# A change to a kernel

A Trainium2 kernel in raw Bass. Each change is traced through the code before it is run; then its result is given, and at the end why.

## The inputs

From the reference program:

~~~python
kernel_name = 'mk_adj_preln_d1_adj_r2_b2a7dd'
_drawn_inputs = setup_inputs
def setup_inputs(seed: int=0):
    np.random.seed(seed)
    _w = jnp.asarray
    def _rec_inputs():
        import jax
        import jax.numpy as jnp
        _gk = jax.random.key(seed)
        x = 7.22e-05 + 1 * jax.random.normal(jax.random.fold_in(_gk, 1), (4096, 512), jnp.float32)
        _a = jax.random.bernoulli(jax.random.fold_in(_gk, 2), 0.00195312, (4096, 4096))
        _a = jnp.logical_or(_a, jnp.swapaxes(_a, -1, -2))
        _a = jnp.logical_or(_a, jnp.eye(4096, dtype=bool))
        _af = _a.astype(jnp.float32)
        adj = _af
        return (x, adj)
    x, adj = _rec_inputs()
    def _L0_gnn_setup():
        import jax, jax.numpy as jnp
        import numpy as np
        N = 4096
        D = 512
        key = jax.random.key(seed)
        ks = jax.random.split(key, 13)
        w_scale = 1.0 / np.sqrt(D)
        inp = {'query': jax.random.normal(ks[0], (N, D), dtype=jnp.float32), 'key': jax.random.normal(ks[1], (N, D), dtype=jnp.float32), 'value': jax.random.normal(ks[2], (N, D), dtype=jnp.float32), 'adj_matrix': jax.random.randint(ks[3], (N, N), 0, 2).astype(jnp.float32), 'Wq': jax.random.normal(ks[4], (D, D), dtype=jnp.float32) * w_scale, 'bq': jax.random.normal(ks[5], (D,), dtype=jnp.float32) * 0.01, 'Wk': jax.random.normal(ks[6], (D, D), dtype=jnp.float32) * w_scale, 'bk': jax.random.normal(ks[7], (D,), dtype=jnp.float32) * 0.01, 'Wv': jax.random.normal(ks[8], (D, D), dtype=jnp.float32) * w_scale, 'bv': jax.random.normal(ks[9], (D,), dtype=jnp.float32) * 0.01, 'Wm': jax.random.normal(ks[10], (D, D), dtype=jnp.float32) * w_scale, 'bm': jax.random.normal(ks[11], (D,), dtype=jnp.float32) * 0.01}
        return inp
    _L0_gnn_all = _L0_gnn_setup()
    _L0_gnn_in = {k: v for k, v in _L0_gnn_all.items() if k in ('key', 'value', 'Wq', 'bq', 'Wk', 'bk', 'Wv', 'bv', 'Wm', 'bm')}
    del _L0_gnn_all
    return {'x': x, 'adj': adj, 'L0_gnn_key': _L0_gnn_in['key'], 'L0_gnn_value': _L0_gnn_in['value'], 'L0_gnn_Wq': _L0_gnn_in['Wq'], 'L0_gnn_bq': _L0_gnn_in['bq'], 'L0_gnn_Wk': _L0_gnn_in['Wk'], 'L0_gnn_bk': _L0_gnn_in['bk'], 'L0_gnn_Wv': _L0_gnn_in['Wv'], 'L0_gnn_bv': _L0_gnn_in['bv'], 'L0_gnn_Wm': _L0_gnn_in['Wm'], 'L0_gnn_bm': _L0_gnn_in['bm']}
def setup_inputs(seed=0):
    import zlib
    import numpy as np
    out = dict(_drawn_inputs(seed))
    spreads = {}
    factors = {'L0_gnn_bq': 64.0, 'L0_gnn_bk': 64.0, 'L0_gnn_bv': 6.089, 'L0_gnn_bm': 5.69}
    for name, (base, spread) in spreads.items():
        noise = np.random.default_rng([zlib.crc32(name.encode()), seed]).standard_normal(out[name].shape)
        drawn = base * np.exp(spread * noise) if base else spread * noise
        out[name] = jnp.asarray(drawn.astype(out[name].dtype))
    for name, factor in factors.items():
        out[name] = (out[name] * factor).astype(out[name].dtype)
    return out
~~~

## The kernel

This version passes the check below. Parts that the changes do not touch are left out, as marked.

~~~python
import concourse.bass as bass
from concourse import mybir
from contextlib import ExitStack
def adjacency_attention(nc, x, adj, key, value, Wq, bq, Wk, bk, Wv, bv, Wm, bm, out):
    fp32 = mybir.dt.float32
    fp16 = mybir.dt.float16
    bf16 = mybir.dt.bfloat16
    i32 = mybir.dt.int32
    ALU = mybir.AluOpType
    ACT = mybir.ActivationFunctionType
    X = mybir.AxisListType.X
    ABSMAX = bass.bass_isa.ReduceOp.absmax
# ... lines 13 to 16 left out
    CW = 512
    CM = CW // P
    NC = M // CW
    NB = N // P
    STEPS = NB * NC
    PASS = 2 * NC
    NPASS = STEPS // PASS
    LAG_P = 9
    LAG_V = 11
    NPAIR = NC // 2
# ... lines 27 to 35 left out
    with ctx:
        def sb(name, shape, dt=fp32):
            return ctx.enter_context(nc.sbuf_tensor(name, shape, dt))
        def sem(name):
            return ctx.enter_context(nc.semaphore(name))
# ... lines 41 to 50 left out
        qT = sb("qT", [P, 2, 2, ND, P], fp16)
        pT = sb("pT", [P, 2, 2, CM, P], fp16)
# ... lines 53 to 62 left out
        tb = early[:, :].bitcast(fp16).rearrange("p (h n) -> p h n", h=2)
        def small_of(name, table, kept):
            at = sum(list(table.values())[:list(table).index(name)]) + (P if kept is early else 0)
# ... lines 66 to 70 left out
        UNITS = [(5, 4), (7, 6)]
        FACTORS = [(w, f) for w in range(len(UNITS)) for f in ("B11", "B21", "B22", "T1", "T2", "T3", "T4")]
        kt = nc.dram_tensor("key_factors", [len(FACTORS), P, 4 * CW], fp16, kind="Internal")
        kst = sb("kst", [P, 7, NPAIR])
        fixed = sb("fixed", [P, 8])
        mhalf, half, hscale, eps, ounit, qk = [fixed[:, k:k + 1] for k in (0, 1, 3, 4, 5, 6)]
        halves, ones, one = fixed[:, 1:3], fixed[:, 7:8], fixed[0:1, 7:8]
        rs = sb("rs", [P, 2, 4, NPAIR])
        unit = sb("unit", [P, 2, NPAIR])
# ... lines 80 to 84 left out
        S = [bank("S0"), bank("S1")]
        R = ctx.enter_context(nc.psum_tensor("R", [P, 4, 512], fp32))
        W, O, M0 = [R[:, 0, :], bank("W1")], [R[:, 1, :], R[:, 2, :]], R[:, 3, :]
# ... lines 88 to 99 left out
        wrow, once = W[1], W[1][:, 0:1]
# ... lines 101 to 105 left out
        RING = [W[0], O[0], O[1], M0]
        ROUND = {0: [W[0], O[0], O[1], S[0]], 1: [W[0], O[0], O[1], S[0]], 2: [W[0], O[0], O[1], S[1]]}
        B_BANKS = [M1, W[0], O[1], M0]
        def bank_of(n):
            if FILLS[n] == "B":
                return B_BANKS[n - FILLS.index("B")]
# ... lines 112 to 115 left out
        def last_in_bank(n):
            return max((k for k in range(n) if bank_of(k) is bank_of(n)), default=None)
# ... lines 118 to 125 left out
        def v_tiles(s, half):
# ... lines 127 to 130 left out
            return range(a, middle) if half == 0 else range(middle, b)
        HS = 512.0
        def k_stage(g):
            return Kbuf[:, g * 2048:(g + 1) * 2048].rearrange("p (j d) -> p j d", j=CM)
        def k_pair(g, half, s, n=1):
            at = (g * 2 + half) * ND * CW + s * CW
            return Kbuf[:, :].bitcast(fp16)[:, at:at + n * CW]
        V_PARTS = [(g * CM, CM) for g in range(NC - 1)] + [(M // P - 4, 2), (M // P - 2, 1), (M // P - 1, 1)]
# ... lines 139 to 145 left out
        def v_pair(j, half):
            at = (2 * j + half) * D
# ... lines 148 to 150 left out
        UNIT, NU, MAKE_STEP, FIRST = 4, len(UNITS), 19, 4
        RING_Q, MIX_Q = (4, 5, 6), 7
        def group_at(i, j):
            if isinstance(i, int) and i + j // PASS <= 0:
                return j % NC
            return (FIRST_ORDER if j % PASS < NC else SECOND_ORDER)[j % NC]
        def probs_group_at(i, j):
            return group_at(i, j) if isinstance(i, int) and i + j // PASS <= 0 or j % PASS < NC else SECOND_PROBS[j % NC]
# ... lines 159 to 163 left out
            at = UNIT * 2 * ND * CW + (q * 4 + h * 2 + s) * CW
            return Kbuf[:, :].bitcast(fp16)[:, at:at + CW]
        def ring_slot(q):
            at = UNIT * 2 * ND * CW + q * 4 * CW
            return Kbuf[:, :].bitcast(fp16)[:, at:at + 4 * CW]
        def z_slot(p, g):
            return Zbuf[:, p, g * CW:(g + 1) * CW]
        SUM_U, SUM_W = [z_slot(1, one) for one, _ in UNITS], [z_slot(1, two) for _, two in UNITS]
        FULLS = [z_slot(0, 4), z_slot(0, 5)]
        mixes = Zbuf[:, 0, (NC - 2) * CW:NC * CW]
        qS = ring_slot(MIX_Q).rearrange("p (h s n) -> p h s n", h=2, s=2 * ND)
# ... lines 175 to 181 stand in the diff
            return {"A": W[1], "VB": O[0]}.get(what, M1)
        def blk(ap, s):
            return ap[:, s * P:(s + 1) * P]
        w_in = [sem(f"w_in{k}") for k in range(ND)]
        m_in, wv_in, bm_in = sem("m_in"), sem("wv_in"), sem("bm_in")
        b_in = sem("b_in")
        k_in = [sem(f"k_in{g}") for g in range(NC)]
        v_in = [sem(f"v_in{g}") for g in range(len(V_PARTS))]
        x_in = sem("x_in")
        x2_in = sem("x2_in")
        adj_in = [sem(f"adj_in{s}") for s in range(ADJ_SLOTS)]
# ... lines 193 to 236 left out
        scores_done = sem("scores_done")
# ... lines 238 to 245 left out
        pT_spare = [sem(f"pT_spare{s}") for s in range(2)]
        last_row, last_T, last_hi, last_lo = sem("last_row"), sem("last_T"), sem("last_hi"), sem("last_lo")
        p_hi = sem("p_hi")
        p_lo = sem("p_lo")
        pv_done = sem("pv_done")
        split_seen, slot_seen = sem("split_seen"), sem("slot_seen")
        rsum_ready = sem("rsum_ready")
        outp_done = sem("outp_done")
        xr_ready = sem("xr_ready")
        res_ready = sem("res_ready")
        kb_stored, kt_stored = sem("kb_stored"), sem("kt_stored")
# ... lines 257 to 263 stand in the diff
        def wait(eng, s, v):
            if not (isinstance(v, int) and v <= 0):
                eng.wait_ge(s, v)
        class Step:
            def __init__(self, i, j):
                self.t, self.j, self.c, self.p = PASS * i + j, j, j % NC, (j // NC) % 2
                self.b = 2 * i + j // NC
                fixed = isinstance(i, int)
                t, b = (self.t, self.b) if fixed else (PASS + j, 2 + j // NC)
                late = fixed and i > 0
                self.has_scores = not late or t < STEPS
                self.has_max = t >= 1 and (not late or t - 1 < STEPS)
                self.has_P = t >= LAG_P and (not late or t - LAG_P < STEPS)
# ... lines 277 to 283 stand in the diff
                        return None
                    n = self.b + (3 if self.c >= 5 else 2)
                    return n if not late or n <= NB else None
                self.stats = row_at(0, self.c == 5)
                self.halves_h = row_at(1, self.c == 6)
                self.turned = row_at(2, self.c == 7)
                self.projected = row_at(3, self.c == 7)
                self.scaled = row_at(4, j in (0, NC + 4))
                self.halves_q = row_at(5, j in (0, NC + 1))
                self.has_next = not late or b + 1 < NB
                self.has_exp = b >= 1 and (not late or b - 1 < NB)
                self.has_out = b >= 2 and (not late or b - 2 < NB)
                self.more_adj = not late or t + ADJ_SLOTS < STEPS
                self.more_x = self.halves_q is not None and (not late or self.halves_q < NB)
                self.pair = NPAIR * 2 * i + (j - LAG_P) // 2
                self.p_turn = PASS // 2 * i + (j - LAG_P + 1) // 2
                self.p_before = PASS // 2 * i + (j - LAG_P) // 2
                self.v_turn = PASS // 2 * i + (j - LAG_V) // 2
                self.g = group_at(i, j)
                self.in_slot = NC * (j // NC) + (self.g if fixed and i == 1 else (FIRST_ORDER, SECOND_PROBS)[j // NC].index(self.g))
                self.strassen = self.has_scores and (not fixed or i >= FIRST - 1)
                self.unit, self.w = None, 0
                if self.strassen and UNIT <= j < NC:
                    self.w, self.unit = (j - UNIT) // 2, (j - UNIT) % 2
                elif self.strassen and j >= NC and j % 2 == 0:
                    self.w, self.unit = (j - NC) // 4, 2 + (j - NC) // 2 % 2
                self.nth = i - (FIRST - 1)
                self.prefetch = self.strassen and (not fixed or i < NPASS - 1)
                self.making = self.t - MAKE_STEP if fixed and MAKE_STEP - 1 <= self.t < MAKE_STEP + 2 * len(PIECES) else None
                self.adj_n = (PASS // ADJ_SLOTS) * i + j // ADJ_SLOTS
# ... lines 314 to 327 left out
        def slot_of(u, turn):
            if spare(u):
                return adjb[:, turn, :].bitcast(fp16).rearrange("p (h m n) -> p h m n", h=2, m=CM)
# ... lines 331 to 338 left out
        def rows_p(s):
            if spare(s.t - LAG_P):
                return qT[:, (s.j - LAG_P) % 2, :, :, :].rearrange("p h s n -> p h (s n)")
            return osb[:, :].bitcast(fp16).rearrange("p (h n) -> p h n", h=2) if second(s) else ph[:, :, :]
        def run(engine, step):
            for i in range(FIRST):
                for j in range(PASS):
                    step(Step(i, j))
            with engine.Fori(FIRST, NPASS - 1) as i:
                for j in range(PASS):
                    step(Step(i, j))
            for j in range(PASS):
# ... lines 351 to 355 left out
        def _(sp):
# ... lines 357 to 359 left out
            kv = key.rearrange("(g j p) d -> g p j d", p=P, j=CM)
# ... lines 361 to 371 left out
            def load_factor(what, q):
                sp.dma_start(ring_slot(q), kt[FACTORS.index(what), :, :]).then_inc(kr_in[q] if q in kr_in else kept_in, 16)
# ... lines 374 to 390 left out
            def step(s):
                rows = row[:, :, :].rearrange("p h d -> p (h d)")
                if s.turned is not None and not (isinstance(s.t, int) and s.t < PASS):
                    h_T(s)
                if s.strassen and s.j == 5:
                    wait(sp, scores_done, s.t)
                    load_factor((1, "B21"), 4)
                if s.strassen and s.j == 6:
                    wait(sp, unit_mm, 6 * s.nth + 3)
                    load_factor((1, "T1"), 5)
                    wait(sp, scores_done, s.t)
                    load_factor((1, "B22"), 6)
                if s.strassen and s.j == 7:
                    sp.wait_ge(kt_stored, 16 * 2 * len(PIECES))
                    wait(sp, scores_done, s.t)
                    load_factor((0, "T3"), 4)
                if s.strassen and s.j == 8:
                    wait(sp, scores_done, s.t)
                    load_factor((1, "T3"), 6)
                if s.strassen and s.j == 9:
                    wait(sp, scores_done, s.t)
# ... lines 412 to 416 left out
                if s.turned is not None and isinstance(s.t, int) and s.t < PASS:
                    h_T(s)
                if s.has_P:
                    u = s.j - LAG_P
                    wait(sp, p_lo, s.t - LAG_P + 1)
                    sp.sem_inc(split_seen, 1)
                    turn = s.t - LAG_P
                    if not isinstance(s.t, int) or turn < STEPS - NC:
                        wait(sp, pv_done, s.t - LAG_P - 1)
                    elif turn >= STEPS - NC + 2:
                        wait(sp, pv_done, turn - 3)
                    sp.sem_inc(slot_seen, 1)
# ... lines 429 to 434 stand in the diff
                    if s.has_next:
                        wait(sp, qp_done, s.b + 2)
                        sp.sem_inc(slot_seen, 1)
                    sp.dma_start_transpose(ho[:, :, :, :].rearrange("p h s n -> p (h s) n"), rows).then_inc(o_in, 16)
                if s.halves_q is not None:
                    wait(sp, q_split, s.halves_q - 1)
                    sp.sem_inc(split_seen, 1)
                    wait(sp, scores_done, NC * (s.halves_q - 2))
                    sp.sem_inc(slot_seen, 1)
                    sp.dma_start_transpose(qT[:, 1 - s.p, :, :, :].rearrange("p h s n -> p (h s) n"), rows).then_inc(q_in, 16)
# ... lines 445 to 449 left out
                    if first_out:
                        in_pairs(sp, M // P - 2)
                    wait(sp, stored, 16 * o)
                    sp.dma_start(xr[:, :], x[bass.ds(o * P, P), :]).then_inc(x2_in, 16)
                if isinstance(s.t, int) and s.t < len(V_LOADS):
                    load_values(V_LOADS[s.t])
                if s.making is not None:
                    if s.making in (1, 3, 5, 7, 9, 11):
                        w, k = divmod(s.making // 2, 3)
                        factor, g, at = (("B11", UNITS[w][0], 0), ("B21", UNITS[w][0], 2), ("B22", UNITS[w][1], 2))[k]
# ... lines 460 to 470 stand in the diff
                    if k == 0:
                        sp.wait_ge(kb_stored, 16 * 3 * NU)
                        sp.wait_ge(x_step, chain_before(8))
                        sp.wait_ge(scores_done, 43)
                    sp.wait_ge(kt_stored, 16 * (28 if k == 3 else 16))
                    load_factor(kept[k], k)
                if isinstance(s.t, int) and s.t in (49, 50, 51):
                    if s.t == 49:
                        sp.wait_ge(x_step, chain_before(16))
                        sp.wait_ge(scores_done, 47)
                    load_factor((0, ("B21", "T1", "B22")[s.t - 49]), RING_Q[s.t - 49])
                if s.strassen and s.j == 7:
                    wait(sp, unit_mm, 6 * s.nth + 6)
                    load_factor((0, "T4"), 5)
                if s.prefetch and s.j in (13, 14, 15):
                    wait(sp, scores_done, s.t)
# ... lines 487 to 499 left out
        def _(pool):
# ... lines 501 to 505 left out
            def identity(nth):
                pool.memset(ident[:, :], 0.0).then_inc(ident_ready, 1)
                pool.wait_ge(ident_ready, 2 * nth - 1)
# ... lines 509 to 511 left out
            def rstd_of(n):
                wait(pool, stats_ready, n)
                nc.gpsimd.tensor_tensor(rstd[:, 0:1], mv[:, 1:2], eps[:, :], ALU.add).then_inc(var_ready, 1)
# ... lines 515 to 519 left out
            def weighted_sum(total, term, weights, k, bias, done):
# ... lines 521 to 524 left out
                else:
# ... lines 526 to 529 left out
                    last = nc.gpsimd.tensor_tensor(total, total, term, ALU.add)
# ... lines 531 to 541 left out
            def root_of(what):
                pool.wait_ge(wide_done, TOPS[what])
                nc.gpsimd.tensor_tensor(gmax[0:1, 5:6], gmax[0:1, 2:3] if what == "VB" else gmax[0:1, 6:7], half[0:1, :], ALU.pow)\
                    .then_inc(top_ready, 1)
            def first_row_units(k):
# ... lines 547 to 549 left out
                nc.gpsimd.tensor_scalar(unit[:, 0, k:k + 1], kst[:, 5, k:k + 1], qfirst[:, 2:3], None, ALU.mult)
# ... lines 551 to 563 left out
            def row_mixes(i):
                nth = i - (FIRST - 1)
                wait(pool, q_in, 16 * (2 * i + 1))
                wait(pool, p_lo, PASS * (i - 1) + NC)
                for p, full in enumerate(FULLS):
                    hi, lo = [qT[:, p, h, :, :].rearrange("p s n -> p (s n)") for h in range(2)]
                    nc.gpsimd.tensor_tensor(full, hi, lo, ALU.add).then_inc(s_steps, 1)
                s1, s2, s3, s4 = [mixes[:, k * 256:(k + 1) * 256] for k in range(4)]
                a11, a12, a21, a22 = [full[:, k:k + 256] for full in FULLS for k in (0, 256)]
                wait(pool, s_steps, 4 * nth + 2)
                nc.gpsimd.tensor_tensor(s1, a21, a22, ALU.add).then_inc(s_steps, 1)
                nc.gpsimd.tensor_tensor(s3, a11, a21, ALU.subtract)
                wait(pool, s_steps, 4 * nth + 3)
                nc.gpsimd.tensor_tensor(s2, s1, a11, ALU.subtract).then_inc(s_steps, 1)
                wait(pool, s_steps, 4 * nth + 4)
                nc.gpsimd.tensor_tensor(s4, a12, s2, ALU.subtract).then_inc(s_made, 1)
            def step(s):
                if s.stats is not None and isinstance(s.t, int) and s.t < NC:
# ... lines 582 to 603 left out
                for half in range(2):
                    for j in v_tiles(s, half):
# ... lines 606 to 609 left out
                if s.stats is not None and not (isinstance(s.t, int) and s.t < NC):
# ... lines 611 to 613 left out
                if isinstance(s.t, int) and s.t == STEPS - PASS:
                    pool.wait_ge(kt_stored, 16 * 2 * len(PIECES))
                    identity(2)
                if s.c == 2 and s.has_out:
# ... lines 618 to 620 left out
                    nc.gpsimd.tensor_tensor(xr[:, :], xr[:, :], obias[:, :], ALU.add).then_inc(xr_ready, 1)
            run(pool, step)
        @block.tensor
        def _(pe):
# ... lines 625 to 649 left out
            def flat_max(what, part, cols):
# ... lines 651 to 654 left out
                for c in range(cols):
                    last = nc.tensor.matmul(M1[0:1, c * P:(c + 1) * P], part[:, c:c + 1], ident[:, :], start=True, stop=True)
# ... lines 657 to 665 left out
            def bank_of_next():
                before = last_in_bank(fill)
                if before is not None:
                    by_act = read_by_act(before)
                    pe.wait_ge(start_act if by_act else start_dve, reads(before, by_act))
                elif bank_of(fill) is S[1]:
# ... lines 672 to 708 left out
            def sum_over_partitions(ps, part):
                return nc.tensor.matmul(ps, ones.to_broadcast([P, P]), part, start=True, stop=True)
# ... lines 711 to 715 left out
            def transpose_key(g):
                pe.wait_ge(k_in[g], 16)
                for s in range(ND):
                    ps = bank_of_next()
                    for m in range(CM):
                        last = nc.tensor.transpose(blk(ps, m), k_stage(g)[:, m, s * P:(s + 1) * P], ident[:, :])
                    filled(last)
            def unread(n):
                for _ in range(n):
                    nc.tensor.matmul(S[1][:, 0:P], ident[:, :], ident[:, :], start=True, stop=True)
# ... lines 726 to 744 left out
            sum_over_partitions(S[1][:, :], sum_q).then_inc(aside_mm, 1)
# ... lines 746 to 765 left out
            def unit_product(ps, lhs, q, start):
                for f in range(2):
                    last = split_product(ps[:, :], [lhs[:, h, f, :] for h in range(2)], [ring(q, h, f) for h in range(2)],
                                         start and f == 0, f == 1, added=not start)
                return last
            def step(s):
                if s.has_scores:
# ... lines 773 to 777 left out
                        pe.wait_ge(start_dve, reads(last_fill(s.t), False))
                    if s.unit is None:
                        wait(pe, z1_ready, s.t - 1)
                        for f in range(ND):
                            last = split_product(S[s.j % 2][:, :], [qT[:, s.p, h, f, :] for h in range(2)],
                                                 [k_pair(s.g, h, f) for h in range(2)], f == 0, f == ND - 1)
                        last.then_inc(scores_done, 1)
                    elif s.unit == 0:
                        wait(pe, z1_ready, s.t - 1)
                        pe.wait_ge(kept_in, 16 * 4)
                        unit_product(S[s.j % 2], qT[:, 0, :, 0:2, :], 2 * s.w, True).then_inc(unit_mm, 1)
# ... lines 789 to 797 stand in the diff
                        unit_product(S[s.j % 2], qS[:, :, 0:2, :], 5, True).then_inc(unit_mm, 1)
                    elif s.unit == 2:
                        if s.w == 0:
                            wait(pe, kr_in[4], 64 * s.nth + 48)
                        else:
                            wait(pe, z1_ready, s.t - 1)
                            wait(pe, kr_in[6], 48 * s.nth + 48)
                        unit_product((W[0], S[0])[s.w], qS[:, :, 4:6, :], (4, 6)[s.w], True).then_inc(scores_done, 1)
                    else:
                        wait(pe, z1_ready, s.t - 1)
                        if s.w == 0:
                            wait(pe, kr_in[5], 48 * s.nth + 48)
                        else:
                            wait(pe, kr_in[4], 64 * s.nth + 64)
                        unit_product((W[0], S[0])[s.w], qT[:, 1, :, 2:4, :], (5, 4)[s.w], False).then_inc(scores_done, 1)
# ... lines 813 to 833 left out
                if s.has_V:
                    jw = s.j - LAG_V
                    if isinstance(s.t, int) and s.t - LAG_V >= STEPS - NC:
                        landed(pe, s.t - LAG_V, jw % 2, 1)
                    else:
                        wait(pe, pT_in[jw % 2], 16 * (s.v_turn + 1))
                    if jw % NC == 0:
                        wait(pe, o_split, s.b - 2)
                        if isinstance(s.t, int) and s.t < LAG_V + PASS:
                            pe.wait_ge(bias_read, 1)
                            if s.t > LAG_V:
                                pe.wait_ge(start_dve, reads(len(FILLS) - 1, False))
                    if isinstance(s.t, int) and s.t < LAG_V + NC:
# ... lines 847 to 852 stand in the diff
                            unit_product(S[s.j % 2], qS[:, :, 6:8, :], 6, False).then_inc(scores_done, 1)
                        tile = probs_group_at(s.i, jw) * CM + m
                        last = split_product(O[(jw // NC) % 2][:, :], [slot_of(s.t - LAG_V, jw % 2)[:, h, m, :] for h in range(2)],
                                             [v_pair(tile, h) for h in range(2)],
                                             jw % NC == 0 and m == 0, jw % NC == NC - 1 and m == CM - 1)
                    last.then_inc(pv_done, 1)
                if s.projected is not None:
                    if isinstance(s.t, int) and s.t < NC:
                        pe.wait_ge(k_small, 4 * NPAIR)
                    elif isinstance(s.t, int) and s.t < PASS:
                        pe.wait_ge(start_dve, reads(FILLS.index("B"), False))
                    project_q(s.projected, s.projected - 4)
                if s.c == 3 and s.has_out and last_out(s):
                    pe.wait_ge(ident_ready, 4)
                    for f in range(ND):
                        pe.wait_ge(last_row, f // 2 + 1)
                        last = nc.tensor.transpose(blk((M0, W[0])[f // 2], f % 2), blk(xq, f), ident[:, :])
# ... lines 870 to 891 left out
        def _(act):
            for n, b in enumerate((bq, bk, bv)):
                act.dma_start(bias_rows[n:n + 1, :], b.rearrange("(a d) -> a d", a=1)).then_inc(b_in, 16)
            def h_T(n, out_before):
                wait(act, xT_done, n)
                wait(act, outp_done, out_before)
                nc.scalar.activation(ho[:, 0, :, :].rearrange("p s n -> p (s n)"), M0[:, :], ACT.Copy).then_inc(h_hi, 1)
            def q_high(n, p):
                wait(act, qTp_done, n)
                nc.scalar.activation(qT[:, p, 0, :, :].rearrange("p s n -> p (s n)"), M0[:, :], ACT.Copy).then_inc(q_hi, 1)
            fill = 0
            def high_of(dst, scale):
                nonlocal fill
                act.wait_ge(start_mm, fill + 1)
                nc.scalar.activation(dst, bank_of(fill)[:, :], ACT.Copy, scale=scale).then_inc(start_hi, 1)
                fill += 1
            def high_of_pair(dst, scale):
                nonlocal fill
                nc.scalar.activation(dst, pair_of_banks(fill), ACT.Copy, scale=scale).then_inc(start_hi, 2)
# ... lines 911 to 920 left out
            def square_key(g, nth):
                act.wait_ge(k_in[g], 16)
                if nth > 0:
                    act.wait_ge(k_sum, nth)
# ... lines 925 to 927 left out
            def weights_transposed():
                nonlocal fill
                act.wait_ge(k_sum, NC)
                for k in range(0, ND, 2):
                    act.wait_ge(start_mm, fill + 2)
                    nc.scalar.activation(WmT[:, k:k + 2, :].rearrange("p k d -> p (k d)"), pair_of_banks(fill), ACT.Copy).then_inc(start_act, 2)
# ... lines 934 to 943 left out
            def high_b_of(k):
                nonlocal fill
                nc.scalar.activation(B_sb[:, 0, k, :], bank_of(fill)[:, :], ACT.Copy, scale=b_scale).then_inc(start_hi, 1)
# ... lines 947 to 955 left out
            nc.scalar.activation(qbias[:, :], S[1][:, :], ACT.Copy).then_inc(aside_read, 1)
            act.wait_ge(aside_mm, 2)
            nc.scalar.activation(qk, once, ACT.Copy).then_inc(aside_read, 1)
# ... lines 959 to 971 left out
                scrap = pT[:, :, :, :, :].rearrange("p a b m n -> p (a b m n)").bitcast(bf16)[:, 0:m * D]
                nc.scalar.activation(scrap, v_stage(j, m), ACT.Square, accum_out=vsum[:, g:g + 1]).then_inc(v_sum, 1)
            def value_high(j):
                if j == 0:
                    act.wait_ge(v_small, 4)
                if j >= 2:
                    in_pairs(act, j - 2)
                if by_pool(j):
                    act.wait_ge(v_scaled, sum(by_pool(k) for k in range(j + 1)))
                    nc.scalar.activation(v_pair(j, 0), v_stage(j), ACT.Copy).then_inc(v_hi, 1)
# ... lines 982 to 991 stand in the diff
                        wait(act, exp_done, s.pair + 1)
                    if isinstance(s.t, int) and s.t - LAG_P < SECOND_ROW:
                        wait(act, pT_in[1 - u % 2], 16 * s.p_turn)
                    elif isinstance(s.t, int) and s.t - LAG_P >= STEPS - NC:
                        landed(act, s.t - LAG_P, u % 2, 0)
                    else:
                        wait(act, pT_in[u % 2], 16 * s.p_before)
                    if isinstance(s.t, int) and s.t - LAG_P == SECOND_ROW:
                        in_pairs(act, M // P - 1)
                    nc.scalar.activation(rows_p(s)[:, 0, :], probs_of(s.i, u), ACT.Copy, scale=PSCALE).then_inc(p_hi, 1)
                if s.making is not None and s.making >= 0:
                    half = s.making % 2
                    act.wait_ge(x_step, chain_before(s.making // 2 + 1))
                    wait(act, kt_stored, 16 * s.making)
                    nc.scalar.activation(tb[:, 0, :], XF[:, half * 256:(half + 1) * 256], ACT.Copy).then_inc(kt_hi, 1)
# ... lines 1007 to 1028 left out
                if s.strassen and s.j == 2:
                    act.wait_ge(x_step, chain_before(len(PIECES)))
                    wait(act, scores_done, PASS * s.i)
                    wait(act, s_made, s.nth + 1)
                    nc.scalar.activation(qS[:, 0, :, :].rearrange("p s n -> p (s n)"), mixes, ACT.Copy).then_inc(s_hi, 1)
                for j in v_tiles(s, 1):
                    value_high(j)
                if s.halves_h is not None:
# ... lines 1037 to 1040 left out
                    nc.scalar.activation(row[:, 0, :], xq[:, :], ACT.Copy, scale=rstd[:, 2:3]).then_inc(h_hi, 1)
                if s.c == 3 and s.has_out and last_out(s):
                    act.wait_ge(outp_done, NB - 1)
                    for h in range(2):
                        act.wait_ge(last_T, h + 1)
                        nc.scalar.activation(ho[:, 0, 2 * h:2 * h + 2, :].rearrange("p s n -> p (s n)"), (M0, W[0])[h][:, 0:256],
                                             ACT.Copy).then_inc(last_hi, 1)
                if s.c == 3 and s.has_out and not last_out(s):
# ... lines 1049 to 1051 left out
                    nc.scalar.activation(row[:, 0, :], O[s.p][:, :], ACT.Copy, scale=rsum[:, 2:3]).then_inc(o_hi, 1)
                if s.halves_q is not None:
                    wait(act, q_scaled, s.halves_q)
                    wait(act, h_in, 16 * (s.halves_q - 1))
                    nc.scalar.activation(row[:, 0, :], xq[:, :], ACT.Copy).then_inc(q_hi, 1)
# ... lines 1057 to 1064 left out
        def _(dve):
# ... lines 1066 to 1073 left out
            def row_dot(n, qst=qst):
                nc.vector.tensor_tensor_reduce(out=xq[:, :], in0=xq[:, :], in1=wrow[:, :], scale=1.0, scalar=0.0, op0=ALU.mult,
                                               op1=ALU.add, accum_out=qst[:, 4:5]).then_inc(dot_done, 1)
            def row_scales(n, q, qst=qst):
# ... lines 1078 to 1083 left out
                nc.vector.scalar_tensor_tensor(out=q, in0=M1[:, :], scalar=ast[:, 5:6], in1=qbias[:, :],
                                               op0=ALU.mult, op1=ALU.add).then_inc(q_small, 1)
# ... lines 1086 to 1096 left out
            def row_mix(n, scale, qst=qst):
                wait(dve, dot_done, n)
                nc.vector.tensor_scalar(qst[:, 5:6], qst[:, 4:5], scale, qk, ALU.mult, ALU.add).then_inc(mix_ready, 1)
            def row_units(n, p, a, b, before):
                wait(dve, q_small, Q_SMALL * n)
                dve.wait_ge(k_small, 4 * NPAIR)
                nc.vector.tensor_scalar(unit[:, p, a:b], kst[:, 5, a:b], qst[:, 2:3], None, ALU.mult)
# ... lines 1104 to 1114 left out
            def q_low(n, p):
                wait(dve, q_hi, n)
                nc.vector.tensor_tensor(qT[:, p, 1, :, :].rearrange("p s n -> p (s n)"), M0[:, :],
                                        qT[:, p, 0, :, :].rearrange("p s n -> p (s n)"), ALU.subtract).then_inc(q_ready, 1)
# ... lines 1119 to 1195 left out
            nc.vector.tensor_reduce(bdot[:, ND:ND + 1], bdot[:, 0:ND], X, ALU.add).then_inc(bdot_ready, 1)
# ... lines 1197 to 1246 left out
            def add_bias():
                dve.wait_ge(bm_in, 16)
                dve.wait_ge(bias_mm, 1)
                nc.vector.tensor_tensor(obias[:, :], O[0][:, :], obias[:, :], ALU.add).then_inc(bias_read, 1)
# ... lines 1251 to 1255 left out
            def make_factor(m):
                w, t, f = PIECES[m]
                b11, b12, b21, b22 = [[k_pair(g, h, f + at) for h in range(2)] for at in (0, 2) for g in UNITS[w]]
                terms = {"T1": [(b12[0], b11[0], ALU.subtract), (None, b12[1], ALU.add), (None, b11[1], ALU.subtract)],
                         "T2": [(b22[0], None, ALU.subtract), (None, b22[1], ALU.add)],
                         "T4": [(b21[0], None, ALU.subtract), (None, b21[1], ALU.add)],
                         "T3": [(b22[0], b12[0], ALU.subtract), (None, b22[1], ALU.add), (None, b12[1], ALU.subtract)]}
                wait(dve, kt_lo, 2 * m)
                for k, (first, second, op) in enumerate(terms[t]):
                    wait(dve, x_step, chain_before(m) + k)
                    nc.vector.tensor_tensor(XF[:, :], XF[:, :] if first is None else first,
                                            XF[:, :] if second is None else second, op).then_inc(x_step, 1)
            def tile_max(s):
                if s.has_max:
                    if not s.has_scores:
                        wait(dve, drop_ready, s.t)
                    q, c = (s.j - 1) // NC % 2, group_at(s.i, s.j - 1)
                    last = tile_of(s.i, s.j - 1)
                    nc.vector.tensor_tensor_reduce(out=last, in0=drop[:, :], in1=last, scale=1.0, scalar=-3.4e38,
                                                   op0=ALU.add, op1=ALU.max, accum_out=cmx[:, q, c:c + 1])\
                        .then_inc(cmax_ready, 1)
                    if s.c == 0:
                        wait(dve, cmax_ready, s.t)
                        nc.vector.tensor_reduce(smx[:, q, 0:NPAIR], cmx[:, q, :].rearrange("p (a b) -> p a b", b=2), X, ALU.max)\
                            .then_inc(rowmax_ready, 1)
                        wait(dve, exp_done, NPAIR * (s.b - 2))
                        nc.vector.tensor_copy(smx[:, q, NPAIR:2 * NPAIR], unit[:, q, :]).then_inc(smax_ready, 1)
                        wait(dve, rowmax_ready, 3 * s.b - 2)
                        nc.vector.tensor_tensor(smx[:, q, 0:NPAIR], smx[:, q, 0:NPAIR], unit[:, q, :], ALU.mult).then_inc(rowmax_ready, 1)
                        wait(dve, rowmax_ready, 3 * s.b - 1)
                        nc.vector.tensor_reduce(smx[:, q, 2 * NPAIR:2 * NPAIR + 1], smx[:, q, 0:NPAIR], X, ALU.max).then_inc(rowmax_ready, 1)
                        wait(dve, rowmax_ready, 3 * s.b)
                        nc.vector.tensor_scalar(smx[:, q, 2 * NPAIR + 1:2 * NPAIR + 2], smx[:, q, 2 * NPAIR:2 * NPAIR + 1], -1.0, None,
                                                ALU.mult).then_inc(smax_ready, 1)
            def step(s):
# ... lines 1291 to 1299 stand in the diff
                    wait(dve, p_lo, PASS * (s.i - 1) + NC + 2 * s.w + 1)
                    wait(dve, mixed, 2 * NU * s.nth + 2 * s.w + 1)
                    nc.vector.tensor_tensor(SUM_W[s.w], S[s.j % 2][:, :], SUM_U[s.w], ALU.add).then_inc(mixed, 1)
                    tile_max(s)
                if s.has_scores:
                    if isinstance(s.t, int) and s.t < NC:
                        dve.wait_ge(first_units, 2 * (s.c // 2 + 1))
                    elif s.c == 0:
                        wait(dve, units_ready, 2 * s.b)
                    if isinstance(s.t, int) and NC <= s.t < NC + ND:
                        dve.wait_ge(wv_seen, 1)
# ... lines 1311 to 1313 left out
                    wait(dve, scores_done, s.t + 1)
                    wait(dve, adj_in[s.j % ADJ_SLOTS], 16 * (s.adj_n + 1))
                    wait(dve, p_lo, s.t - PASS - s.j + s.in_slot + 1)
                    wait(dve, drop_ready, s.t)
                    shift = rs[:, r, 3, s.g // 2:s.g // 2 + 1]
                    if not s.unit:
                        nc.vector.scalar_tensor_tensor(out=z, in0=S[s.j % 2][:, :], scalar=shift,
                                                       in1=adjb[:, s.j % ADJ_SLOTS, :], op0=ALU.add, op1=ALU.mult)\
                            .then_inc(z1_ready, 1)
                    else:
                        late = (W[0], S[0])[s.w]
                        bank, other = ((S[s.j % 2], SUM_U[s.w]), (late, SUM_W[s.w]), (late, SUM_U[s.w]))[s.unit - 1]
                        wait(dve, mixed, 2 * NU * s.nth + 2 * s.w + 2)
                        nc.vector.scalar_tensor_tensor(out=z, in0=bank[:, :], scalar=shift, in1=other,
# ... lines 1328 to 1334 stand in the diff
                        widest("K2", 1).then_inc(wide_done, 1)
                    if s.t == 1:
                        key_scales("K2")
                    if s.t == 3:
                        key_scales("K3")
                    if s.t == VB_LARGEST:
                        dve.wait_ge(v_sum, len(V_PARTS))
                        nc.vector.tensor_reduce(wmax[:, 4:5], vsum[:, :], X, ALU.max).then_inc(part_max, 1)
                if s.stats is not None:
                    row_stats(s.stats)
                if s.has_P:
                    u = s.j - LAG_P
                    wait(dve, p_hi, s.t - LAG_P + 1)
                    nc.vector.scalar_tensor_tensor(out=rows_p(s)[:, 1, :], in0=probs_of(s.i, u), scalar=PSCALE,
                                                   in1=rows_p(s)[:, 0, :], op0=ALU.mult, op1=ALU.subtract).then_inc(p_lo, 1)
                if s.strassen and s.j == 3:
                    wait(dve, s_hi, s.nth + 1)
                    nc.vector.tensor_tensor(qS[:, 1, :, :].rearrange("p s n -> p (s n)"), mixes,
                                            qS[:, 0, :, :].rearrange("p s n -> p (s n)"), ALU.subtract).then_inc(s_ready, 1)
                if s.making is not None and s.making >= 0:
                    dve.wait_ge(kt_hi, s.making + 1)
                    half = s.making % 2
                    nc.vector.tensor_tensor(tb[:, 1, :], XF[:, half * 256:(half + 1) * 256], tb[:, 0, :], ALU.subtract).then_inc(kt_lo, 1)
# ... lines 1358 to 1368 left out
                if s.has_scores:
                    wait(dve, abs_ready, s.t + 1)
                    if s.stats is not None:
# ... lines 1372 to 1395 left out
                if s.stats is not None:
                    mean_var()
                if s.halves_h is not None:
                    normalise(s.halves_h)
                if s.making is not None and s.making % 2 == 1 and s.making < 2 * len(PIECES) - 2:
                    make_factor((s.making + 1) // 2)
                if s.c == 3 and s.has_out:
                    o, q = s.b - 2, s.p
                    wait(dve, exp_done, NPAIR * (o + 1))
                    nc.vector.tensor_reduce(rsum[:, 0:1], psums[:, q, :], X, ALU.add).then_inc(rsum_ready, 1)
# ... lines 1406 to 1409 left out
                    if last_out(s):
# ... lines 1411 to 1415 left out
                        for h in range(2):
                            dve.wait_ge(last_hi, h + 1)
                            nc.vector.tensor_tensor(ho[:, 1, 2 * h:2 * h + 2, :].rearrange("p s n -> p (s n)"), (M0, W[0])[h][:, 0:256],
# ... lines 1419 to 1424 left out
                if s.halves_h is not None:
# ... lines 1426 to 1429 left out
                if s.turned is not None:
                    wait(dve, h_split, s.turned - 1)
                    row_dot(s.turned)
                if s.projected is not None:
                    row_scales(s.projected, xq[:, :])
                    row_mix(s.projected, rstd[:, 1:2])
                if s.scaled is not None:
                    row_units(s.scaled, 1 - s.p, 0, NPAIR, 2 * (s.scaled - 2))
                if s.halves_q is not None:
                    wait(dve, q_hi, s.halves_q)
                    nc.vector.tensor_tensor(row[:, 1, :], xq[:, :], row[:, 0, :], ALU.subtract).then_inc(q_split, 1)
                if s.c == 6 and s.has_out:
# ... lines 1442 to 1445 left out
                    if last_out(s):
                        for h, ps in enumerate((M1, O[1 - s.p])):
                            dve.wait_ge(outp_done, NB + h)
                            cols = slice(h * 256, (h + 1) * 256)
                            nc.vector.scalar_tensor_tensor(out=xr[:, cols], in0=ps[:, 0:256], scalar=ounit[:, :], in1=xr[:, cols],
                                                           op0=ALU.mult, op1=ALU.add).then_inc(res_ready, 1)
                    else:
                        nc.vector.scalar_tensor_tensor(out=xr[:, :], in0=M1[:, :], scalar=ounit[:, :], in1=xr[:, :],
                                                       op0=ALU.mult, op1=ALU.add).then_inc(res_ready, 1)
# ... lines 1455 to 1475 left out
~~~

## The check

Each version is built for the chip and then run in the instruction-level simulator with its race detector on. The run must end, and the outputs must be finite and agree with the reference within bounds. A version can fail by a data race, a semaphore race, a deadlock, NaN or inf, wrong values, a read of memory that it has not written, or a refusal by the build. The simulator fills memory that was never written with NaN and refuses most reads of bytes that still belong to an earlier tile.

## Change 1, to the kernel above

~~~diff
--- before.py
+++ after.py
@@ -175,7 +175,8 @@
         XF = W[0]
         CHAIN = {"T1": 3, "T2": 2, "T4": 2, "T3": 3}
         PIECES = [(w, t, s) for w in range(NU) for s in range(2) for t in CHAIN]
-        HEAD = {1: (1, 2, 3, 4, 4, 5), 2: (8, 9, 10, 11, 11, 12), 3: (14, 15, 16, 17, 17, 18)}
+        HEAD = {1: (1, 2, 3, 4, 4, 5), 2: (8, 9, 10, 11, 11, 12), 3: (14, 15, 16, 17, 17, 18),
+                4: (21, 22, 23, 24, 24, 25), 5: (29, 30, 31, 32, 32, 33), 6: (37, 38, 39, 40, 40, 41)}
         def chain_before(m):
             return sum(CHAIN[t] for _, t, _ in PIECES[:m])
         def top_bank(what):
@@ -257,7 +258,7 @@
         kept_in, kr_in = sem("kept_in"), {q: sem(f"kr_in{q}") for q in RING_Q}
         x_step, kt_hi, kt_lo = sem("x_step"), sem("kt_hi"), sem("kt_lo")
         s_steps, s_made, s_hi, s_ready = sem("s_steps"), sem("s_made"), sem("s_hi"), sem("s_ready")
-        unit_mm, p1_ready, mixed, y_ready = sem("unit_mm"), sem("p1_ready"), sem("mixed"), sem("y_ready")
+        unit_mm, mixed, y_ready = sem("unit_mm"), sem("mixed"), sem("y_ready")
         Q_SMALL = 5
         TOPS = {"A": 1, "K0": 2, "K1": 3, "K2": 4, "K3": 5, "VB": 6}
         KPAIRS = {"K0": (0, 1), "K1": (1, 2), "K2": (2, 3), "K3": (3, 4)}
@@ -277,7 +278,7 @@
                 self.has_V = t >= LAG_V and (not late or t - LAG_V < STEPS)
                 self.i = i
                 def row_at(stage, steady):
-                    if fixed and self.t < 21:
+                    if fixed and self.t < 42:
                         found = [n + 1 for n in HEAD if HEAD[n][stage] == self.t]
                         return found[0] if found else None
                     if not steady:
@@ -429,6 +430,12 @@
                     sp.dma_start_transpose(slot_of(turn, u % 2).rearrange("p h m n -> p (h m) n"),
                                            rows_p(s).rearrange("p h n -> p (h n)"))\
                         .then_inc(pT_spare[u % 2] if spare(turn) else pT_in[u % 2], 16)
+                if s.making is not None:
+                    if s.making >= 0:
+                        (w, t, part), half = PIECES[s.making // 2], s.making % 2
+                        dst = kt[FACTORS.index((w, t)), :, :].rearrange("p (h s n) -> p h s n", h=2, s=2)
+                        sp.wait_ge(kt_lo, s.making + 1)
+                        sp.dma_start(dst[:, :, part, half * 256:(half + 1) * 256], tb[:, :, :]).then_inc(kt_stored, 16)
                 if s.c == 4 and s.has_out and not last_out(s):
                     wait(sp, o_split, s.b - 1)
                     sp.sem_inc(split_seen, 1)
@@ -460,11 +467,6 @@
                         raw = Kbuf[:, :].bitcast(fp16)[:, g * 2 * ND * CW:(g + 1) * 2 * ND * CW]\
                             .rearrange("p (h n) -> p h n", h=2)[:, :, at * CW:(at + 2) * CW]
                         sp.dma_start(kt[FACTORS.index((w, factor)), :, :].rearrange("p (h n) -> p h n", h=2), raw).then_inc(kb_stored, 16)
-                    if s.making >= 0:
-                        (w, t, part), half = PIECES[s.making // 2], s.making % 2
-                        dst = kt[FACTORS.index((w, t)), :, :].rearrange("p (h s n) -> p h s n", h=2, s=2)
-                        sp.wait_ge(kt_lo, s.making + 1)
-                        sp.dma_start(dst[:, :, part, half * 256:(half + 1) * 256], tb[:, :, :]).then_inc(kt_stored, 16)
                 kept = [(0, "B11"), (0, "T2"), (1, "B11"), (1, "T2")]
                 if isinstance(s.t, int) and s.t in (43, 44, 45, 48):
                     k = (43, 44, 45, 48).index(s.t)
@@ -789,9 +791,6 @@
                         pe.wait_ge(kt_lo, 2 * len(PIECES))
                         wait(pe, s_ready, s.nth + 1)
                         unit_product(W[0], qS[:, :, 2:4, :], 2 * s.w + 1, True).then_inc(unit_mm, 1)
-                        wait(pe, kr_in[4], 64 * s.nth + 16 * (s.w + 1))
-                        wait(pe, p1_ready, NU * s.nth + s.w + 1)
-                        unit_product(S[s.j % 2], qT[:, 0, :, 2:4, :], 4, False).then_inc(scores_done, 1)
                     elif s.unit == 1:
                         wait(pe, z1_ready, s.t - 1)
                         wait(pe, kr_in[5], 48 * s.nth + 16 * (s.w + 1))
@@ -847,6 +846,10 @@
                         for m in range(CM):
                             in_pairs(pe, (s.t - LAG_V) * CM + m)
                     for m in range(CM):
+                        if s.unit == 0 and m == CM - 1:
+                            wait(pe, kr_in[4], 64 * s.nth + 16 * (s.w + 1))
+                            wait(pe, mixed, 2 * NU * s.nth + 2 * s.w + 1)
+                            unit_product(S[s.j % 2], qT[:, 0, :, 2:4, :], 4, False).then_inc(scores_done, 1)
                         if s.unit == 1 and m == CM - 1:
                             wait(pe, mixed, 2 * NU * s.nth + 2 * s.w + 2)
                             wait(pe, kr_in[6], 48 * s.nth + 16 * (s.w + 1))
@@ -982,10 +985,6 @@
                 else:
                     nc.scalar.activation(v_pair(j, 0), v_stage(j), ACT.Copy, scale=v_scale).then_inc(v_hi, 1)
             def step(s):
-                if s.unit == 0:
-                    wait(act, unit_mm, 6 * s.nth + 3 * s.w + 1)
-                    wait(act, p_lo, PASS * (s.i - 1) + NC + 2 * s.w + 2)
-                    nc.scalar.activation(SUM_U[s.w], S[s.j % 2][:, :], ACT.Copy).then_inc(p1_ready, 1)
                 if s.has_P:
                     u = s.j - LAG_P
                     if u % 2 == 0:
@@ -1291,9 +1290,10 @@
                 r = s.p
                 z = tile_of(s.i, s.j)
                 if s.unit == 0:
-                    wait(dve, p1_ready, NU * s.nth + s.w + 1)
+                    wait(dve, p_lo, PASS * (s.i - 1) + NC + 2 * s.w + 2)
                     wait(dve, unit_mm, 6 * s.nth + 3 * s.w + 2)
-                    nc.vector.tensor_tensor(SUM_U[s.w], W[0][:, :], SUM_U[s.w], ALU.add).then_inc(mixed, 1)
+                    nc.vector.tensor_tensor(SUM_U[s.w], W[0][:, :], S[s.j % 2][:, :], ALU.add).then_inc(mixed, 1)
+                    tile_max(s)
                 if s.unit == 1:
                     wait(dve, unit_mm, 6 * s.nth + 3 * s.w + 3)
                     wait(dve, drop_ready, s.t)
@@ -1328,7 +1328,7 @@
                                                        op0=ALU.add, op1=ALU.add).then_inc(y_ready, 1)
                         wait(dve, y_ready, 3 * NU * s.nth + (s.w + 1 if s.unit == 1 else NU * (1 + s.w) + s.unit - 1))
                         nc.vector.tensor_tensor(z, z, adjb[:, s.j % ADJ_SLOTS, :], ALU.mult).then_inc(z1_ready, 1)
-                if s.unit != 1:
+                if s.unit not in (0, 1):
                     tile_max(s)
                 if isinstance(s.t, int):
                     if s.t == 0:
~~~

### Trace

1. The hunks in order.
   - `HEAD` gains rows 4, 5 and 6 (steps 21 to 41).
   - Semaphore `p1_ready` goes.
   - `row_at` uses the table for `self.t < 42` instead of 21. This touches every row stage.
   - SP: the store of `tb` to `kt` (`kt_stored`) moves up, to just after the probability transpose.
   - PE: unit 0's third product (`S[s.j % 2]`, ring slot 4, `scores_done`) leaves the score block. It goes before the last V tile and now waits for `mixed`.
   - ACT: the copy of `S[s.j % 2]` into `SUM_U`, with its waits on `unit_mm` and `p_lo`, goes.
   - DVE: the `SUM_U` add reads `W[0]` and `S[s.j % 2]` directly, waits for `p_lo`, and is followed by `tile_max(s)`.
   - The later `tile_max` is skipped for units 0 and 1.

2. Sizes: CW = 512, NC = 8, PASS = 16, NB = 32. Is the longer `HEAD` consistent with the steady rule `n = self.b + (3 if self.c >= 5 else 2)`? Stage 0 at t = 21 has b = 2 and c = 5, so n = 5, and `HEAD[4][0]` gives 5. At t = 29 and 37 both give 6 and 7. Stages 1 and 2 agree likewise, at 22/23, 30/31 and 38/39.

3. Stage 3 moves one step later, from 23, 31, 39 to 24, 32, 40. Stage 5 stays at 25 for row 5, moves from 32 to 33 for row 6, and stays at 41 for row 7. Within one DVE step `row_scales` stands before `row_units`, so a projection and a scaling both at step 24 come in a usable order. The older entries 11, 11 and 17, 17 have the same shape.

4. Stage 4 is steady at `j in (0, NC + 4)`. Formerly row 5 came at t = 28 (j = 12, b = 3, n = 5), row 6 at 32, row 7 at 44 and row 8 at 48. Now `HEAD` gives row 5 at 24, row 6 at 32 and row 7 at 40. Does the steady rule then resume with row 8? At t = 44, i = 2, j = 12, b = 5 and c = 4. The table no longer applies (44 is not below 42), `steady` holds, and n = 5 + 2 = 7. So `self.scaled` is 7 at step 40 and again at step 44.

5. DVE thus executes `row_units(7, 0, 0, NPAIR, 10)` twice: 1 - s.p is 0 at j = 8 and at j = 12. The printed line rewrites `unit[:, p, a:b]` from `qst[:, 2:3]`, and row 8's statistics first come at t = 45, so the printed value is repeated. The argument `2 * (s.scaled - 2)` is a running base of 10 in both calls. Lines 1104 to 1114, which hold the remaining waits and increments, are left out. If `units_ready` rises there, as `wait(dve, units_ready, 2 * s.b)` suggests, every later wait on it is met a row early. That is a serious fault, but its exact form rests on unseen lines.

6. SP: can the moved store deadlock or reorder? It waits `kt_lo >= making + 1`, which DVE raises in the same step after `p_lo`. The transpose ahead of it waits on `p_lo` of the same step. Its `then_inc` is unchanged, and ACT's reuse of `tb` still waits `kt_stored, 16 * s.making`. The DMAs that read back `kt` wait on full counts. No cycle appears in the printed lines.

7. PE and DVE at the first Strassen step, i = 3, j = 4, t = 52, w = 0. PE issues unit product 1 into S[0], then product 2 into W[0]; `unit_mm` reaches 2. DVE waits `unit_mm >= 2` and adds. PE later waits `mixed >= 1` before accumulating into S[0], so the read of S[0] precedes the third write. At j = 6, w = 1, the third product waits `mixed >= 3`, the matching count. The V block before it needs transposes issued in earlier steps, and DVE does not wait for `scores_done` until after `mixed`. This closes without a deadlock.

8. The removed ACT copy carried `p_lo, PASS * (s.i - 1) + NC + 2 * s.w + 2`, which protects the probability data formerly in `SUM_U`. DVE now carries it with the same value, 42 at t = 52. Step 51 already raised it to 51 - 9 + 1 = 43. That guard is intact.

9. Are the new operands legal? `W[0]` is `R[:, 0, :]`, PSUM, and S[0] is a PSUM bank. `tensor_tensor(SUM_U, W[0], S[...])` therefore has two PSUM tensor inputs. The Trainium skill's page "PSUM — Partial Sum Buffer" says a VectorE instruction may take at most one, and that with two the second is read as zeros and no error is reported. `SUM_U` would then hold the second product alone, without the first. Every score from `SUM_U` and `SUM_W` in both units would lose that term. Whether the builder rejects such operands is not shown by the code.

10. The moved `tile_max(s)`: which wait covers its input `drop`? Inside, the wait is conditional: `if not s.has_scores: wait(dve, drop_ready, s.t)`. At t = 52 `has_scores` is true, so no wait is issued there. Formerly the call stood after the score block, which runs `wait(dve, drop_ready, s.t)`. Unit 1 repeats that wait by hand before its early call. Unit 0's new block has only `p_lo` and `unit_mm`.

11. Could those two waits imply drop 51? `p_lo >= 42` is older than step 51. `unit_mm >= 2` comes from PE, whose waits there are `z1_ready >= 51` (tiles up to 50), `kept_in`, `kt_lo` and `s_ready`. `s_ready` is raised at j = 3 in the DVE stream ahead of `wait(dve, abs_ready, s.t + 1)`. None of these is `drop_ready >= 52`. The prior step's `abs_ready >= 52` shows tile 51's absolute values, not the finished mask. The producer's line is left out.

12. If that producer is another engine, the read of `drop` is plainly unordered. If it is DVE itself, program order still does not suffice: the "VectorE: DVE Perf Modes" page of the Trainium skill warns that DRAIN does not make a same-engine read-after-write safe and that a semaphore is needed. One intervening operation removed the staleness in its measurement, but that is not a semaphore ordering. The passing code waits for `drop_ready` explicitly, before every earlier use. The same omission recurs at j = 6 and in every later Strassen pass.

13. Ranking. The duplicate scaling at t = 44 comes first in time but its harm depends on unseen lines; a wait it meets early may also leave accesses unordered. At t = 52 `tile_max` reads `drop` with no printed ordering; if the left-out lines add none either, a race detector would report it during the run. The two-PSUM add would give wrong scores only at the comparison, or a refusal if the builder checks it. The forecast is a data race, with build refusal and wrong values as the main alternatives.

Verdict before the run: it fails with a data race (chance of passing: 4 in 100).

### Result

The version was refused by the build.

~~~text
AssertionError: tensor_tensor: in0 and in1 cannot both be in PSUM; an instruction reads at most one non-scalar input from PSUM (copy one to SBUF first)
  line 1063, in adjacency_attention: @block.vector
  line 1455, in _: run(dve, step)
  line 347, in run: step(Step(i, j))
  line 1295, in step: nc.vector.tensor_tensor(SUM_U[s.w], W[0][:, :], S[s.j % 2][:, :], ALU.add).then_inc(mixed, 1)
~~~

## Trying a fix

Step 9 found this: at line 1295, in0 `W[0]` and in1 `S[s.j % 2]` are both PSUM. One of the two products must reach SBUF before the add. Repairs also cover step 10's missing `drop_ready` wait and step 4's duplicate row 7 scaling.

~~~diff
--- before.py
+++ after.py
@@ -259,5 +259,5 @@
         x_step, kt_hi, kt_lo = sem("x_step"), sem("kt_hi"), sem("kt_lo")
         s_steps, s_made, s_hi, s_ready = sem("s_steps"), sem("s_made"), sem("s_hi"), sem("s_ready")
-        unit_mm, mixed, y_ready = sem("unit_mm"), sem("mixed"), sem("y_ready")
+        unit_mm, p1_ready, mixed, y_ready = sem("unit_mm"), sem("p1_ready"), sem("mixed"), sem("y_ready")
         Q_SMALL = 5
         TOPS = {"A": 1, "K0": 2, "K1": 3, "K2": 4, "K3": 5, "VB": 6}
@@ -279,5 +279,5 @@
                 self.i = i
                 def row_at(stage, steady):
-                    if fixed and self.t < 42:
+                    if fixed and self.t < 45:
                         found = [n + 1 for n in HEAD if HEAD[n][stage] == self.t]
                         return found[0] if found else None
@@ -1292,6 +1292,10 @@
                 if s.unit == 0:
                     wait(dve, p_lo, PASS * (s.i - 1) + NC + 2 * s.w + 2)
+                    wait(dve, unit_mm, 6 * s.nth + 3 * s.w + 1)
+                    nc.vector.tensor_copy(SUM_U[s.w], S[s.j % 2][:, :]).then_inc(p1_ready, 1)
+                    wait(dve, p1_ready, NU * s.nth + s.w + 1)
                     wait(dve, unit_mm, 6 * s.nth + 3 * s.w + 2)
-                    nc.vector.tensor_tensor(SUM_U[s.w], W[0][:, :], S[s.j % 2][:, :], ALU.add).then_inc(mixed, 1)
+                    nc.vector.tensor_tensor(SUM_U[s.w], W[0][:, :], SUM_U[s.w], ALU.add).then_inc(mixed, 1)
+                    wait(dve, drop_ready, s.t)
                     tile_max(s)
                 if s.unit == 1:
~~~

The copy has one PSUM input, and `p1_ready` orders it before the add; `mixed` still covers both reads of the banks. The early maximum gains its guard, and a table bound of 45 drops only the scaling at step 44, since no other stage falls on steps 42 to 44. The restored semaphore fitted before. The remaining risk is a hidden buffer or count in the left-out lines that depends on the rows moved to steps 24, 32 and 40. A pass is more likely than not. Chance of passing: 72 in 100.

The patched version passed the check.

The run confirms that the patched version builds and passes in the simulator; it was not run on a chip. The patch cures the fault: DVE copies `S[s.j % 2]` to SBUF first. It gives up the single add and the removal of `p1_ready`. Keeping the copy on ACT, as in the passing kernel, would also meet the operand rule, at the price of the change's removal of that copy. Neither the `drop_ready` wait nor the bound of 45 was tested alone, so neither is proven needed.

## Why change 1 failed

The builder holds a VectorE instruction to one tensor input from PSUM, a rule of operands that no wait can satisfy. The PSUM page of the Trainium skill states the same limit. In the passing kernel ACT's copy of the first product into `SUM_U[s.w]`, announced by `p1_ready`, gave the add an SBUF operand.

On a chip. The build refuses this version, so no program exists and nothing reaches a chip.

The trace in hindsight. Step 9 found the operand pair but left open "Whether the builder rejects such operands", and step 13 ranked the build refusal below a race. Tracing the Python comes before any run, so a certain operand violation had to be ranked ahead of a possible race.

Step 13 placed the scaling at t = 44 "first in time", but that is time in a run this version never reaches. Steps 4 and 5 still hold: with change 1, row 7 is scaled at 40 and again at 44. The patched version drops the second scaling, but no run shows what the duplicate did.

The patched version keeps the early `tile_max(s)` of steps 10 to 12 behind a `drop_ready` wait. Whether it raced without that wait was not run.

To carry over. When a change drops a PSUM-to-SBUF copy and feeds the bank straight into a VectorE instruction, check where all its tensor inputs live: at most one may be in PSUM, and pointer scalars do not count. An operand rule broken at build time ranks ahead of any race.
